# A change to a kernel

A Trainium2 kernel in raw Bass. Each change is traced through the code before it is run; then its result is given, and at the end why.

## The inputs

From the reference program:

~~~python
kernel_name = 'mk_prb_d1_jaxref_r8_79b53e'
~~~

The reference program's inputs, by name, type and shape:

~~~text
L0_attn_x: float32 [8, 256, 128]
L0_attn_norm_g: float32 [128]
L0_attn_norm_b: float32 [128]
L0_attn_Wq: float32 [128, 1024]
L0_attn_Wkv: float32 [128, 2048]
L0_attn_q_scale: float32 [64]
L0_attn_k_scale: float32 [64]
L0_attn_null_kv: float32 [16, 4, 64]
L0_attn_Wout: float32 [1024, 128]
L0_ffn_sg_w: float32 [256, 128]
L0_ffn_su_w: float32 [256, 128]
L0_ffn_sd_w: float32 [128, 256]
L0_ffn_router_w: float32 [8, 128]
L0_ffn_routing_bias: float32 [8]
L0_ffn_wg: float32 [8, 256, 128]
L0_ffn_wu: float32 [8, 256, 128]
L0_ffn_wd: float32 [8, 128, 256]
~~~

## The kernel

This version passes the check below. Parts that the changes do not touch are left out, as marked.

~~~python
from contextlib import ExitStack
import concourse.bass as bass
from concourse import mybir
F32 = mybir.dt.float32
F32R = mybir.dt.float32r
BF16 = mybir.dt.bfloat16
I32 = mybir.dt.int32
U32 = mybir.dt.uint32
ALU = mybir.AluOpType
ACT = mybir.ActivationFunctionType
AX = mybir.AxisListType
P = 128
BATCH, SEQ, DIM = 8, 256, 128
HEADS, DH, NNULL = 16, 64, 2
INNER = HEADS * DH
E, I, TOPK = 8, 256, 2
NT = BATCH * SEQ // P
TB = SEQ // P
PAIRS = HEADS // 2
# ... lines 20 to 28 left out
SLOT_TILES = NT * TOPK + E - 1
# ... lines 30 to 32 left out
RX, RY, RH = 8, 4, 4
RP = 6
def build(nc, a, out):
    with ExitStack() as ctx:
        def sb(name, shape, dt=F32):
            return ctx.enter_context(nc.sbuf_tensor(name, shape, dt))
        def sem(name):
            return ctx.enter_context(nc.semaphore(name))
        bank = [ctx.enter_context(nc.psum_tensor(f"bank{i}", [P, 512], F32)) for i in range(8)]
        xn_dram = nc.dram_tensor("norm_x", [NT * P, DIM], F32).ap()
# ... lines 43 to 52 stand in the diff
        ident = sb("ident", [P, P])
        tri = sb("tri", [P, P], BF16)
        ones = sb("ones", [P, P], BF16)
# ... lines 56 to 62 stand in the diff
        mhalf = sb("mhalf", [P, 64])
        rslope = sb("rslope", [P, HEADS])
        g_col, b_col = sb("g_col", [P, 1]), sb("b_col", [P, 1])
        arena_a = sb("arena_a", [P, HEADS * K1 + TB * INNER + PAIRS * SEQ])
        free_at = [0, NT * P, HEADS * K1, HEADS * K1 + NT * P]
        x_all, xc, sq0, xn1 = (arena_a[:, i:i + NT * P].rearrange("p (t d) -> p t d", d=DIM) for i in free_at)
        kT = arena_a[:, 0:PAIRS * K1].rearrange("p (c k) -> p c k", k=K1)
        qT = arena_a[:, HEADS * K1:HEADS * K1 + PAIRS * SEQ].rearrange("p (c q) -> p c q", q=SEQ)
        v = arena_a[:, HEADS * K1 + PAIRS * SEQ:HEADS * K1 + PAIRS * SEQ + TB * INNER].rearrange("p (t d) -> p t d", d=INNER)
        arena_b = sb("arena_b", [P, 11008])
        at = [0]
        def carve(n):
            at[0] += n
            return arena_b[:, at[0] - n:at[0]]
        raw_gu = carve(4 * E * P).rearrange("p (w g d) -> p w g d", w=2, d=DIM)
# ... lines 78 to 84 stand in the diff
        ktok = [carve(INNER) for _ in range(2)]
        qtok = [carve(INNER) for _ in range(2)]
        sqb = [carve(512) for _ in range(2)]
        loop_from = at[0]
        mth, mga = ([carve(I) for _ in range(2)] for _ in range(2))
        mh = [carve(I) for _ in range(RH)]
        my = [carve(DIM) for _ in range(RY)]
        at[0] = loop_from
        sim = [carve(KS) for _ in range(2)]
        prob = carve(RP * KS).rearrange("p (h k) -> p h k", k=KS)
        th = carve(I)
        hs = carve(2 * I).rearrange("p (c q) -> p c q", q=SEQ)
        xres = carve(TB * DIM).rearrange("p (t d) -> p t d", d=DIM)
        yg = [carve(TB * TOPK * DIM).rearrange("p (t c d) -> p t c d", c=TOPK, d=DIM),
              sb("yg_odd", [P, TB, TOPK, DIM])]
# ... lines 100 to 120 stand in the diff
        rden = sb("rden", [P, HEADS, TB])
        ssq = [sb(f"ssq{i}", [P, HEADS // 2]) for i in range(2)]
        ssm, rpow, rnorm = (sb(n, [P, 8, HEADS // 2]) for n in ("ssm", "rpow", "rnorm"))
        slot_now = [sb(f"slot_now{i}", [P, TB, TOPK], I32) for i in range(2)]
        w_now = [sb(f"w_now{i}", [P, TB, TOPK]) for i in range(2)]
        rw_raw, rwT = sb("rw_raw", [E, DIM]), sb("rwT", [P, E + 1])
# ... lines 127 to 132 left out
        lg, lth, pr, top, place = (three_d(NT, E) for _ in range(5))
        oh, pick = ([three_d(NT, E) for _ in range(TOPK)] for _ in range(2))
# ... lines 135 to 165 left out
        nk2, nv2 = sb("nk2", [32, 2, DH]), sb("nv2", [32, 2, DH])
        nvT = probT[1][0][:, 0:PAIRS * 36]
        S = {n: sem(n) for n in [
            "x_in0", "x_in1", "rw_in", "small_in", "gu_in", "d_in", "w_in", "o_in",
# ... lines 170 to 182 stand in the diff
        m_in = [sem(f"m_in{r}") for r in range(RX)]
        filled = [sem(f"side{i}_filled") for i in range(2)]
        left = [sem(f"side{i}_left") for i in range(2)]
        gath = [sem(f"gath{i}") for i in range(2)]
# ... lines 187 to 191 left out
        def staged(st, lag):
            return st - lag if 0 <= st - lag < SLOT_TILES else None
        def uses(r, ring):
            return len(range(r, SLOT_TILES, ring))
        side = [bank[5], bank[7]]
        def place_of(kind, i, b):
            return bank[i] if kind in ("tr", "v") and b < 0 else side[i]
# ... lines 199 to 209 left out
        PARTS = {"ahead": ("next",), "ready": ("next",), "first": ("next", "own"), "mid": ("next", "own", "prev"),
                 "last": ("own", "prev"), "drain": ("prev",)}
# ... lines 212 to 215 left out
        def count(part, i, until=HEADS):
            return sum(1 for job in part_jobs(part, i) if job[0] < until)
        def behind(part, b, s, lag):
            if s < lag:
                part, b, s = {"mid": "mid", "last": "mid", "drain": "last"}.get(part), b - 1, s + HEADS
            return [(part, b, job) for job in jobs(part, b, s - lag)] if part else []
# ... lines 222 to 234 left out
        def jobs(part, b, s):
            found = []
            for i in range(2):
                for job in part_jobs(part, i):
                    if job[0] != s:
                        continue
                    found.append((*job[2:], i, jobs_until(part, b, i, s)))
# ... lines 242 to 244 left out
        def head_at(part, s, lag):
            h = s - lag
            return h if (("own" if h >= 0 else "prev") in PARTS[part]) else None
        groups = [([raw_gu[:, w, 2 * e + c, :] for w in range(2) for c in range(2)],
# ... lines 249 to 262 stand in the diff
        def _(sync):
            xv = a["L0_attn_x"].rearrange("b (t p) d -> p (b t) d", p=P)
            sync.dma_start(x_all[:, 0:NT // 2, :], xv[:, 0:NT // 2, :]).then_inc(g.x_in0, 16)
            sync.dma_start(x_all[:, NT // 2:NT, :], xv[:, NT // 2:NT, :]).then_inc(g.x_in1, 16)
            for w, n in enumerate(("L0_ffn_wg", "L0_ffn_wu")):
                sync.dma_start(raw_gu[:, w], a[n].rearrange("e (c p) h -> p (e c) h", p=P)).then_inc(g.gu_in, 16)
            sync.dma_start(raw_d, a["L0_ffn_wd"].rearrange("e p i -> p e i")).then_inc(g.d_in, 16)
# ... lines 270 to 277 stand in the diff
            sync.dma_start(wo[:], a["L0_attn_Wout"].rearrange("(c p) d -> p c d", p=P)).then_inc(g.o_in, 16)
            def experts():
                for n in range(SLOT_TILES):
# ... lines 281 to 285 left out
            for b in range(BATCH):
                sync.wait_ge(g.fin, b + 1)
                sync.dma_start(xres, xb[bass.ds(b, 1)].rearrange("a p t d -> p (a t) d")).then_inc(g.res_in, 16)
                sync.wait_ge(g.fin, b + 2)
                sync.dma_start(ov[bass.ds(b, 1)].rearrange("a p t d -> p (a t) d"), z2).then_inc(g.stored, 16)
            sync.wait_ge(g.stored, 16 * (BATCH + 1))
        @block.gpsimd
        def _(pool):
# ... lines 294 to 324 left out
            for half in range(2):
                tt = slice(half * NT // 2, (half + 1) * NT // 2)
                pool.wait_ge(g.var_ready, half + 1)
                gp.tensor_tensor(rstd[0][:, tt], var[0][:, tt], mhalf[:, tt], ALU.pow).then_inc(g.rstd_ready, 1)
            tt = slice(NT // 2, NT)
            pool.wait_ge(g.xc1_ready, 2)
            pool.wait_ge(g.rstd_ready, 2)
            gp.tensor_tensor(xn1[:, tt, :], xc[:, tt, :], bc(rstd[0][:, tt], DIM), ALU.mult).then_inc(g.xn1b_ready, 1)
# ... lines 333 to 338 left out
            gp.tensor_scalar(var[1][:], var[1][:], 1.0 / DIM, LN_EPS, ALU.mult, ALU.add).then_inc(g.pchain, 1)
            pool.wait_ge(g.pchain, 4)
            gp.tensor_tensor(var[1][:], var[1][:], vsum[1][:], ALU.subtract).then_inc(g.pchain, 1)
# ... lines 342 to 349 left out
            pool.wait_ge(g.n_sm, 1)
            gp.tensor_tensor(nr[:], nsm[:], mhalf[0:32, 0:1], ALU.pow).then_inc(g.n_r, 1)
            def gather(n):
                if n >= RX:
                    pool.wait_ge(g.m_xps, n - RX + 1)
                pool.indirect_dma_start(mx_in[n % RX], None, xn_dram,
                                        bass.IndirectOffsetOnAxis(ap=tok[:, n:n + 1], axis=0)).then_inc(m_in[n % RX], 16)
            def norms(b, job):
                kind, c, w, t, i, n = job
                if kind == "kq":
                    j = nth(c, w, t)
                    nb = b + 1
                    pool.wait_ge(g.ssm_ready, 8 * nb + j + 1)
                    if w == 0:
                        gp.tensor_tensor(rnorm[:, j, :], ssm[:, j, :], mhalf[:, 0:HEADS // 2],
                                         ALU.pow).then_inc(g.r_ready, 1)
                    else:
                        gp.tensor_tensor(rpow[:, j, :], ssm[:, j, :], mhalf[:, 0:HEADS // 2],
                                         ALU.pow).then_inc(g.pw, 1)
                        pool.wait_ge(g.pw, 4 * nb + 2 * c + t + 1)
                        gp.tensor_tensor(rnorm[:, j, :], rpow[:, j, :], rslope[:, c * 8:c * 8 + 8],
                                         ALU.mult).then_inc(g.r_ready, 1)
            def scale_by_norm(b, job):
                kind, c, w, t, i, n = job
                if kind == "kq":
                    j = nth(c, w, t)
                    pool.wait_ge(g.r_ready, 8 * (b + 1) + j + 1)
# ... lines 377 to 401 stand in the diff
                        if job[0] == "kq":
                            pool.wait_ge(g.pn, TB * (HEADS * b + s))
                        scale_by_norm(job_b, job)
                    if h is not None and h % 2:
# ... lines 406 to 423 stand in the diff
                        gp.tensor_copy(w_now[b % 2][:], wts[:, bass.ds(b * TB, TB), :]).then_inc(g.now, 1)
                        pool.wait_ge(g.now, 2 * b + 2)
                        for t in range(TB):
                            for c in range(TOPK):
                                pool.indirect_dma_start(yg[b % 2][:, t, c, :], None, yg_dram,
                                                        bass.IndirectOffsetOnAxis(ap=slot_now[b % 2][:, t, c:c + 1], axis=0)
                                                        ).then_inc(gath[b % 2], 16)
            ahead = [found for s in range(AHEAD) for found in behind("ahead", -1, s, 1)]
            pool.wait_ge(g.tok_ready, 1)
            pool.wait_ge(g.xn_out, 16)
            for n in range(RX):
# ... lines 435 to 449 left out
            entry("drain", BATCH, range(DRAIN))
        @block.scalar
        def _(act):
            sc = nc.scalar
# ... lines 454 to 460 left out
            def split_group(n):
                srcs, dst, kind = groups[n]
                w = len(srcs) * P
# ... lines 464 to 472 stand in the diff
                sc.activation(sq0[:, tt, :], xc[:, tt, :], ACT.Square).then_inc(g.sq_ready, 1)
            def turned_out(i):
                act.wait_ge(g.t_ps, i + 1)
                cols = slice(i % 4 * 512, (i % 4 + 1) * 512)
                ps = bank[4 + i % 2][:]
                if i < 8:
                    sc.activation((xn2T if i < 4 else xn1T)[:, cols], ps, ACT.Copy).then_inc(g.t_ev, 1)
                else:
                    sc.activation(xn2T[:, cols], ps, ACT.Identity, scale=g_col[:, 0:1], bias=b_col[:, 0:1]).then_inc(g.t_ev, 1)
            act.wait_ge(g.rw_ps, 1)
            sc.activation(rwT[:, 0:E], bank[7][:, 0:E], ACT.Copy).then_inc(g.rw_ev, 1)
# ... lines 484 to 486 left out
            for i in range(1, 4):
                turned_out(i)
            act.wait_ge(g.lg_ready, 1)
# ... lines 490 to 507 stand in the diff
            act.wait_ge(g.kdim_ready, 1)
            sc.activation(nkT[:], bank[6][:, 256:288], ACT.Copy, scale=kdim[:, 0:1]).then_inc(g.nvT_ready, 1)
            for r, base_p in ((0, 0), (2, DH)):
                sc.activation(nvT[base_p:base_p + DH, :].rearrange("p (q c) -> p q c", c=36)[:, :, r:r + 2],
                              bank[6][base_p:base_p + DH, 288:320].rearrange("p (q c) -> p q c", c=4)[:, :, r:r + 2],
# ... lines 513 to 520 stand in the diff
                                  nkT[r, :].rearrange("p (q c) -> p q c", c=4)[:, :, 2 * half:2 * half + 2],
                                  ACT.Copy).then_inc(g.kt_null, 1)
            def side_out(part, b, job):
                kind, c, w, t, i, n = job
                nb = b + 1
                act.wait_ge(filled[i], n + 1)
                if kind == "kq":
                    j = nth(c, w, t)
                    if part != "ahead" or j >= 2:
                        act.wait_ge(g.ssm_ready, 8 * nb + j - 1)
                    sc.activation(sqb[j % 2], side[i][:], ACT.Square).then_inc(g.ksq, 1)
                    sc.activation((qtok if w else ktok)[t][:, c * 512:(c + 1) * 512], side[i][:], ACT.Copy).then_inc(left[i], 1)
                if kind == "tr":
                    if c == 0 and part != "ready":
# ... lines 535 to 537 left out
                    tt = slice(t * P, (t + 1) * P)
                    if w == 0:
                        ins = sc.activation(kT[:, 4 * c:4 * c + 4, NNULL + t * P:NNULL + (t + 1) * P],
                                            place_of(kind, i, b)[:].rearrange("p (q k) -> p q k", k=P), ACT.Copy,
                                            scale=kdim[:, 0:1])
                    else:
                        ins = sc.activation(qT[:, 4 * c:4 * c + 4, tt],
                                            place_of(kind, i, b)[:].rearrange("p (q k) -> p q k", k=P), ACT.Copy)
                    ins.then_inc(left[i], 1)
                if kind == "v":
                    if part == "ready":
                        act.wait_ge(g.xn_out, 16)
                    if c == 0 and part != "ready":
                        act.wait_ge(g.pvd, FOURS * b + FOURS // 2)
                    if c == 1 and part != "first":
                        act.wait_ge(g.pvd, FOURS * b)
                    sc.activation(v[:, t, c * 512:(c + 1) * 512], place_of(kind, i, b)[:], ACT.Copy).then_inc(left[i], 1)
                if kind == "sh":
                    if part != "first" or c:
# ... lines 557 to 564 stand in the diff
                for s in steps:
                    h = head_at(part, s, 5)
                    if h is not None and h % 4 == 3:
                        f = h // 4
                        act.wait_ge(g.pvd, FOURS * b + f + 1)
                        if part != "first" or f >= 2:
                            act.wait_ge(g.oread, FOURS * b + f - 1)
                        sc.activation(oT[f % 2][:], ofour[:], ACT.Copy).then_inc(g.oev, 1)
                    for job in behind(part, b, s, 1):
                        side_out(*job)
                    h = head_at(part, s, 3)
                    if h is not None and h % 2 == 1:
                        act.wait_ge(g.ptps, HEADS * b + h + 1)
                        if part != "first" or h >= 4:
                            act.wait_ge(g.pvd, FOURS * b + h // 4)
                        sc.activation(probT[1][h // 2 % 2][:], bank[3][:, 0:3 * P], ACT.Copy).then_inc(g.ptev_a, 1)
                    h = head_at(part, s, 1)
                    if h is not None:
                        if part != "first" or h >= RP:
                            act.wait_ge(g.ptps, HEADS * b + h - RP + 1)
                            act.wait_ge(g.pnc, 2 * (PAIRS * b + (h - RP) // 2 + 1))
# ... lines 586 to 592 left out
            def experts():
                for st in range(SLOT_TILES + 6):
                    n = staged(st, 6)
                    if n is not None:
# ... lines 597 to 599 left out
                        sc.activation(my[n % RY], bank[6 + n % 2][:, 0:DIM], ACT.Copy).then_inc(g.m_yev, 1)
                    n = staged(st, 0)
                    if n is not None:
# ... lines 603 to 605 left out
                        sc.activation(mxT[n % RH][:], bank[n % 2][:, 0:P], ACT.Copy).then_inc(g.m_xT, 1)
                    n = staged(st, 4)
                    if n is not None:
# ... lines 609 to 611 left out
                        sc.activation(mhT[n % 2][:], bank[4 + n % 2][:, 0:I], ACT.Copy).then_inc(g.m_hT, 1)
                    n = staged(st, 2)
                    if n is not None:
# ... lines 615 to 617 left out
                        sc.activation(mth[n % 2], bank[2 + n % 2][:, 0:I], ACT.Tanh, scale=0.5).then_inc(g.m_th, 1)
# ... lines 619 to 624 left out
            for b in range(1, BATCH - 1):
                entry("mid", b)
            entry("last", BATCH - 1)
            entry("drain", BATCH, range(DRAIN))
        @block.vector
        def _(dve):
            ve = nc.vector
            chain = [0]
            def link(ins):
                chain[0] += 1
                ins.then_inc(g.chain, 1)
                dve.wait_ge(g.chain, chain[0])
            def split_group(n):
                srcs, dst, kind = groups[n]
# ... lines 639 to 650 stand in the diff
                link(ve.reduce_sum(xsum[0][:, tt], x_all[:, tt, :], AX.X))
                link(ve.tensor_scalar(nmean[0][:, tt], xsum[0][:, tt], -1.0 / DIM, None, ALU.mult))
                ve.tensor_tensor(xc[:, tt, :], x_all[:, tt, :], bc(nmean[0][:, tt], DIM), ALU.add).then_inc(g.xc1_ready, 1)
            for half in range(2):
                tt = slice(half * NT // 2, (half + 1) * NT // 2)
                dve.wait_ge(g.sq_ready, half + 1)
                link(ve.reduce_sum(vsum[0][:, tt], sq0[:, tt, :], AX.X))
                ve.tensor_scalar(var[0][:, tt], vsum[0][:, tt], 1.0 / DIM, LN_EPS, ALU.mult, ALU.add).then_inc(g.var_ready, 1)
            dve.wait_ge(g.rstd_ready, 1)
            dve.wait_ge(g.xc1_ready, 2)
            tt = slice(0, NT // 2)
            ve.tensor_tensor(xn1[:, tt, :], xc[:, tt, :], bc(rstd[0][:, tt], DIM), ALU.mult).then_inc(g.xn1a_ready, 1)
# ... lines 663 to 665 left out
            ve.tensor_scalar(nsm[:], nss[:], L2_EPS2, None, ALU.max).then_inc(g.n_sm, 1)
            link(ve.tensor_scalar(kdim[:], qsc[:], SIM_SCALE, None, ALU.mult))
            ve.tensor_tensor(kdim[:], kdim[:], ksc[:], ALU.mult).then_inc(g.kdim_ready, 1)
            ve.tensor_copy(nv2[:, 0, :], nraw[:, 1, :]).then_inc(g.n2_ready, 1)
            ve.tensor_copy(nv2[:, 1, :], nraw[:, 1, :]).then_inc(g.n2_ready, 1)
# ... lines 671 to 679 left out
            for k in range(NT):
                last = ve.max(top[:, k, :], pr[:, k, :])
            link(last)
            for k in range(NT):
                last = ve.max_index(topi[:, k, :], top[:, k, :], pr[:, k, :])
# ... lines 685 to 688 left out
            for c in range(TOPK):
                last = ve.tensor_tensor(oh[c], front(iota_e[:], NT), bc(topf[:, :, c], E), ALU.is_equal)
# ... lines 691 to 711 left out
            ve.tensor_copy(slot[:], slotf[:]).then_inc(g.slots_ready, 1)
# ... lines 713 to 716 left out
            ve.scalar_tensor_tensor(out=lo_f[:], in0=hi_f[:], scalar=-float(P), in1=places, op0=ALU.mult,
                                    op1=ALU.add).then_inc(g.digits, 1)
            link(ve.tensor_tensor(sl_hi, front(iota_s[:], flat), bc(hi_f[:], SLOT_TILES), ALU.is_equal))
            ve.tensor_scalar(sl_val[:, :, 0, :], sl_hi, part_c[:, 0:1], None, ALU.mult).then_inc(g.hi_ready, 1)
            ve.tensor_tensor(sl_val[:, :, 1, :], sl_hi, bc(first_row[:].rearrange("p t k -> p (t k)"), SLOT_TILES),
                             ALU.mult).then_inc(g.hi_ready, 1)
            dve.wait_ge(g.digits, 1)
            for n in range(flat):
                ve.tensor_scalar(sl_lo[:, n, :], iota_l[:], lo_f[:, n:n + 1], None, ALU.is_equal).then_inc(g.lo_ready, 1)
            link(ve.tensor_tensor(cmp, bc(iota_s[:], E), front(tstart[:], SLOT_TILES), ALU.is_ge))
# ... lines 727 to 734 stand in the diff
            for i in range(2):
                ve.tensor_scalar(nk2[:, i, :], nraw[:, 0, :], nr[:, 0:1], None, ALU.mult).then_inc(g.n2_ready, 1)
# ... lines 737 to 753 stand in the diff
                kind, c, w, t, i, n = job
                nb = b + 1
                if kind == "sh":
                    dve.wait_ge(g.sh_th, 2 * b + c + 1)
                    ve.scalar_tensor_tensor(out=th, in0=th, scalar=1.0, in1=side[i][:, 0:SEQ],
                                            op0=ALU.add, op1=ALU.mult).then_inc(g.sh_a, 1)
                    dve.wait_ge(g.sh_a, 2 * b + c + 1)
# ... lines 761 to 772 stand in the diff
                    dve.wait_ge(g.ksq, 8 * nb + j + 1)
                    ve.reduce_sum(ssq[j % 2][:], sqb[j % 2].rearrange("p (h d) -> p h d", d=DH), AX.X).then_inc(g.red, 1)
                    dve.wait_ge(g.red, 8 * nb + j + 1)
                    if part != "ahead":
                        dve.wait_ge(g.r_ready, 8 * nb + j - 7)
                    ve.tensor_scalar(ssm[:, j, :], ssq[j % 2][:], L2_EPS2, None, ALU.max).then_inc(g.ssm_ready, 1)
            def row_maxima(part, b, s):
                h = head_at(part, s, 0)
                if h is not None:
                    dve.wait_ge(g.sps, HEADS * b + h + 1)
                    if part != "first" or h >= 2:
# ... lines 784 to 789 left out
            def entry(part, b, steps=range(HEADS)):
                whose = PARTS[part]
                nb = b + 1
                for s in steps:
                    h = head_at(part, s, 2)
                    if h is not None:
# ... lines 796 to 798 left out
                        for t, c in ((0, slice(0, K0)), (1, slice(K0, KS))):
                            pr = prob[:, (HEADS * b + h) % RP, c]
                            ve.tensor_scalar(pr, pr, rden[:, h % HEADS, t:t + 1], None, ALU.mult).then_inc(g.pn, 1)
# ... lines 802 to 818 left out
                    if s == 12 and "own" in whose:
                        dve.wait_ge(g.res_in, 16 * b + 16)
                        dve.wait_ge(gath[b % 2], 16 * TB * TOPK * (b // 2 + 1))
                        for k, (src, dst) in enumerate(((xres, z0), (z0, z1))):
                            if k == 1:
                                dve.wait_ge(g.zc, 2 * b + 1)
                            for tt in range(TB):
                                ins = ve.scalar_tensor_tensor(out=dst[:, tt, :], in0=yg[b % 2][:, tt, k, :],
                                                              scalar=w_now[b % 2][:, tt, k:k + 1], in1=src[:, tt, :],
                                                              op0=ALU.mult, op1=ALU.add)
                            ins.then_inc(g.zc, 1)
                    if s == 6 and "prev" in whose:
                        dve.wait_ge(g.oread, FOURS * b)
                        dve.wait_ge(g.zc, 2 * b)
                        dve.wait_ge(g.stored, 16 * b)
# ... lines 834 to 840 stand in the diff
                    if n is not None:
                        ps = bank[2 + n % 2]
                        dve.wait_ge(g.m_th, n + 1)
                        ve.scalar_tensor_tensor(out=mga[n % 2], in0=mth[n % 2], scalar=1.0, in1=ps[:, 0:I],
# ... lines 845 to 848 left out
                        ve.scalar_tensor_tensor(out=mh[n % RH], in0=mga[n % 2], scalar=0.5, in1=ps[:, I:2 * I],
# ... lines 850 to 853 left out
            entry("first", 0)
            for b in range(1, BATCH - 1):
                entry("mid", b)
            entry("last", BATCH - 1)
            entry("drain", BATCH, range(DRAIN))
# ... lines 859 to 868 stand in the diff
                    pe.wait_ge(g.gu_in, 32)
                if n == E:
                    pe.wait_ge(g.d_in, 64)
                if n >= EARLY:
                    pe.wait_ge(g.w_lo, n - EARLY + 1 - by_act(n - EARLY + 1))
                    pe.wait_ge(g.w_act, by_act(n - EARLY + 1))
                for i, src in enumerate(srcs):
                    ins = te.transpose(bank[n % EARLY][:, i * P:(i + 1) * P], src, ident[:])
                ins.then_inc(g.w_ps, 1)
            pe.wait_ge(g.consts, 6)
            pe.wait_ge(g.rw_in, 16)
            te.transpose(bank[7][:, 0:E], rw_raw[:], ident[0:E, 0:E]).then_inc(g.rw_ps, 1)
            def tokens_turned(i):
                if i >= 2:
                    pe.wait_ge(g.t_ev, i - 1)
                src = (xc, xn1, x_all)[i // 4]
                for j in range(4):
                    ins = te.transpose(bank[4 + i % 2][:, j * P:(j + 1) * P], src[:, 4 * (i % 4) + j, :], ident[:])
                ins.then_inc(g.t_ps, 1)
            def logits(i):
                pe.wait_ge(g.t_ev, i + 1)
                for k in range(4 * i, 4 * i + 4):
                    ins = te.matmul(bank[6][:, k * (E + 1):(k + 1) * (E + 1)], xn2T[:, k * P:(k + 1) * P], rwT[:],
                                    start=True, stop=True)
                ins.then_inc(g.lg_ps, 1)
# ... lines 894 to 913 left out
            te.matmul(bank[6][:, P:2 * P], ones[:], oo, start=True, stop=True).then_inc(g.rank_ps, 1)
# ... lines 915 to 921 left out
            pe.wait_ge(g.hi_ready, 2)
            for n in range(flat):
                if n % 8 == 0:
                    pe.wait_ge(g.lo_ready, n + 8)
                ins = te.matmul(bank[7][:, 0:2 * SLOT_TILES], sl_lo[:, n, :], sl_val[:, n, :, :].rearrange("p k n -> p (k n)"),
                                start=n == 0, stop=n == flat - 1)
            ins.then_inc(g.inv_ps, 1)
            for n in range(E, len(groups)):
                transpose_group(n)
            pe.wait_ge(g.n2_ready, 4)
            te.transpose(bank[6][:, 256:288], nk2[:].rearrange("p a d -> p (a d)"), ident[0:32, 0:32]).then_inc(g.n_ps, 1)
            te.transpose(bank[6][:, 288:320], nv2[:].rearrange("p a d -> p (a d)"), ident[0:32, 0:32]).then_inc(g.n_ps, 1)
            def nulls():
                pe.wait_ge(g.nvT_ready, 3)
                pe.wait_ge(g.o_in, 16)
                for p in range(PAIRS):
                    ins = te.matmul(bank[6][0:32, 320:320 + DIM], nvT[:, 32 * p:32 * p + 32], wo[:, p, :],
                                    start=p == 0, stop=p == PAIRS - 1)
# ... lines 940 to 945 stand in the diff
                kind, c, w, t, i, n = job
                nb = b + 1
                tt = slice(t * P, (t + 1) * P)
# ... lines 949 to 959 stand in the diff
                    for q in range(4):
# ... lines 961 to 974 stand in the diff
                        ins = te.transpose(side[i][0:32, k * P:(k + 1) * P], pnull[:, k, :], ident[:])
                ins.then_inc(filled[i], 1)
            def entry(part, b, steps=range(HEADS)):
                whose = PARTS[part]
                for s in steps:
                    todo = jobs(part, b, s)
                    h = head_at(part, s, 4)
                    if h is not None and h % 4 == 3:
                        f = h // 4
                        if part != "first" or f >= 1:
                            pe.wait_ge(g.oev, FOURS * b + f)
                        for p in (2 * f, 2 * f + 1):
                            o = p % 2 * SEQ
                            for half, evacuated in ((0, g.ptev_d), (1, g.ptev_a)):
# ... lines 989 to 991 left out
                                ins = te.matmul(ofour[r, o + P:o + SEQ], v[:, 1, hh * DH:(hh + 1) * DH], pT[:, SEQ:3 * P],
                                                start=False, stop=True)
                        ins.then_inc(g.pvd, 1)
                    h = head_at(part, s, 3)
                    if h is not None:
                        pe.wait_ge(g.pn, TB * (HEADS * b + h + 1))
                        if part != "first" or h >= 2:
                            pe.wait_ge(g.ptev_a if h % 2 else g.ptev_d, PAIRS * b + h // 2)
                        for k, c in enumerate((NNULL, K0 + NNULL, K0 + NNULL + P)):
                            ins = te.transpose(bank[2 + h % 2][:, k * P:(k + 1) * P], prob[:, (HEADS * b + h) % RP, c:c + P], ident[:])
                        ins.then_inc(g.ptps, 1)
                    h = head_at(part, s, 0)
                    if h is not None and h % 2 == 0:
                        if part != "first" or h >= 2:
                            pe.wait_ge(g.ttr, TB * (HEADS * b + h))
                        if h == 0 and part != "first":
                            for i, last in enumerate(LAST_TURNED):
                                pe.wait_ge(left[i], jobs_until("mid", b - 1, i, last + 1))
                        for q0, c0, c1 in ((0, 0, K0), (P, K0, KS)):
                            for half in range(2):
                                r = slice(half * DH, (half + 1) * DH)
                                ins = te.matmul(bank[half][:, c0:c1], qT[r, h // 2, q0:q0 + P], kT[r, h // 2, 0:c1 - c0],
                                                start=True, stop=True)
                        ins.then_inc(g.sps, 2)
                    if s == 13 and "own" in whose:
                        pe.wait_ge(g.sh_h, 2 * b + 2)
                        for c in range(2):
# ... lines 1019 to 1025 stand in the diff
                    if h is not None and h % 4 == 3:
                        f = h // 4
                        if f == 0:
                            if part != "first":
                                pe.wait_ge(g.fin, b + 1)
                            te.matmul(bank[6][:, 0:TB * DIM], nought[:, 0:P], nought[:], start=True, stop=False)
                        pe.wait_ge(g.oev, FOURS * b + f + 1)
                        for p in (2 * f, 2 * f + 1):
                            for t in range(TB):
                                q = p % 2 * SEQ + t * P
                                ins = te.matmul(rows(t), oT[f % 2][:, q:q + P], wo[:, p % PAIRS, :], start=False,
                                                stop=p == -1 and t == TB - 1)
                        ins.then_inc(g.oread, 1)
# ... lines 1039 to 1046 left out
            pe.wait_ge(g.slots_ready, 2)
            e_of = {0: expert_of(0)}
            pe.wait_ge(g.tok_ready, 1)
            entry("ahead", -1, range(AHEAD))
            nulls()
            def experts():
                for st in range(SLOT_TILES + 5):
                    n = staged(st, 0)
                    if n is not None:
                        pe.wait_ge(m_in[n % RX], 16 * (n // RX + 1))
                        if n >= 2:
                            pe.wait_ge(g.m_xT, n - 1)
                        te.transpose(bank[n % 2][:, 0:P], mx_in[n % RX], ident[:]).then_inc(g.m_xps, 1)
                    n = staged(st, 4)
                    if n is not None:
# ... lines 1062 to 1064 left out
                        if n == 1:
                            pe.wait_ge(left[0], count("ahead", 0))
                        for c in range(2):
                            ins = te.transpose(bank[4 + n % 2][:, c * P:(c + 1) * P], mh[n % RH][:, c * P:(c + 1) * P], ident[:])
                        ins.then_inc(g.m_hps, 1)
                    n = staged(st, 2)
                    if n is not None:
# ... lines 1072 to 1075 left out
                        te.matmul(bank[2 + n % 2][:], mxT[n % RH][:], w, start=True, stop=True).then_inc(g.m_gups, 1)
# ... lines 1077 to 1079 left out
                    if n is not None:
# ... lines 1081 to 1088 left out
                        for c in range(2):
                            cc = slice(c * P, (c + 1) * P)
                            ins = te.matmul(bank[6 + n % 2][:, 0:DIM], mhT[n % 2][:, cc], w[:, cc], start=c == 0, stop=c == 1)
# ... lines 1092 to 1123 left out
~~~

## The check

Each version is built for the chip and then run in the instruction-level simulator with its race detector on. The run must end, and the outputs must be finite and agree with the reference within bounds. A version can fail by a data race, a semaphore race, a deadlock, NaN or inf, wrong values, a read of memory that it has not written, or a refusal by the build. The simulator fills memory that was never written with NaN and refuses most reads of bytes that still belong to an earlier tile. The race detector takes semaphore waits and drains, with what follows from them, as order. Queue order serves between TensorE's matmuls and transposes, except in the row-tile case below; on another engine it does not order a compute instruction's write after an earlier compute instruction's read, whatever the distance. It also counts as data races, when nothing orders them, two engines on one PSUM bank and 32-partition quadrant, reads included; two matmuls from different row tiles of one tiling mode into one bank and quadrant; and two Pool instructions in which different Q7 cores both read or both write the same 16 partitions, the cores being counted from each operand's start partition. A wait on an engine's compute instruction covers its earlier compute instructions. Most reads of SBUF or PSUM bytes last written under another tensor's name are refused, padding included.

## Change 1, to the kernel above

~~~diff
--- before.py
+++ after.py
@@ -43,10 +43,10 @@
         yg_dram = nc.dram_tensor("slot_y", [SLOTS, DIM], F32).ap()
         xn1T = sb("xn1T", [P, NT * P])
         xn2T = sb("xn2T", [P, NT * P])
-        wq = [sb("wq_hi", [P, INNER], F32R), sb("wq_lo", [P, INNER], F32R)]
-        wkv = [sb("wkv_hi", [P, 2 * INNER], F32R), sb("wkv_lo", [P, 2 * INNER], F32R)]
+        wq = sb("wq", [P, INNER])
+        wkv = sb("wkv", [P, 2 * INNER])
         wo = sb("wo", [P, PAIRS, DIM])
-        sgu = [sb("sgu_hi", [P, 2 * I], F32R), sb("sgu_lo", [P, 2 * I], F32R)]
+        sgu = sb("sgu", [P, 2 * I])
         sd = sb("sd", [P, 2, DIM])
         egu = sb("egu", [P, E, 2 * I])
         ed = sb("ed", [P, E, 2 * DIM])
@@ -56,7 +56,7 @@
         nought = sb("nought", [P, TB * DIM], BF16)
         bias = sb("bias", [P, KS])
         kdim = sb("kdim", [P, 1])
-        unull = sb("unull", [96, DIM], F32R)
+        unull = sb("unull", [32, DIM])
         wts = sb("wts", [P, NT, TOPK])
         slot = sb("slot", [P, NT, TOPK], I32)
         tile_expert = sb("tile_expert", [P, SLOT_TILES], I32)
@@ -78,7 +78,6 @@
         raw_d = carve(E * I).rearrange("p (e i) -> p e i", i=I)
         raw_sgu = carve(4 * P).rearrange("p (w c d) -> p w c d", w=2, d=DIM)
         raw_sd = carve(I)
-        raw_w = carve(3 * INNER)
         mx_in = [carve(DIM) for _ in range(RX)]
         assert at[0] <= 11008
         at[0] = 0
@@ -100,21 +99,12 @@
         z0, z1, z2 = (carve(TB * DIM).rearrange("p (t d) -> p t d", d=DIM) for _ in range(3))
         assert at[0] <= 11008
         probT = [[sb(f"probT{half}_{i}", [P, 3 * P]) for i in range(2)] for half in range(2)]
-        arena_r = sb("arena_r", [P, 2048], F32R)
-        rt = [0]
-        def carve_r(n):
-            rt[0] += n
-            return arena_r[:, rt[0] - n:rt[0]]
-        xs1, xs2 = ([[carve_r(SEQ), carve_r(SEQ)]] for _ in range(2))
         mxT = [sb(f"mxT{i}", [P, P]) for i in range(RH)]
         mhT = [sb(f"mhT{i}", [P, I]) for i in range(2)]
-        rt[0] = 4 * SEQ
-        for ring in (xs1, xs2):
-            ring.append([carve_r(SEQ), carve_r(SEQ)])
         oT_all = sb("oT", [P, 4 * SEQ])
         oT = [oT_all[:, i * 2 * SEQ:(i + 1) * 2 * SEQ] for i in range(2)]
         ofour = bank[4]
-        pnT = sb("pnT", [96, SEQ], F32R)
+        pnT = sb("pnT", [32, SEQ])
         pnull = sb("pnull", [P, TB, HEADS * NNULL])
         nmx = sb("nmx", [P, HEADS, TB])
         den = sb("den", [P, HEADS, TB])
@@ -170,13 +160,13 @@
             "consts", "poolc", "xc1_ready", "sq_ready", "var_ready", "rstd_ready", "xn1a_ready", "xn1b_ready", "xn2_ready",
             "nm2_ready", "pchain",
             "t_ps", "t_ev", "rw_ps", "rw_ev", "lg_ps", "lg_ready", "lth_ready", "ohs_ready", "rank_ps",
-            "chain", "slots_ready", "digits", "hi_ready", "lo_ready", "inv_ps", "tok_ready", "xn_out", "w_ps", "w_hi", "w_lo", "w_act", "wraw_hi", "wraw_lo",
-            "n_sm", "n_r", "n2_ready", "n_ps", "nvT_ready", "u_ps", "un_hi", "un_ready", "kdim_ready", "kt_null",
+            "chain", "slots_ready", "digits", "hi_ready", "lo_ready", "inv_ps", "tok_ready", "xn_out", "w_ps", "w_lo", "w_act",
+            "n_sm", "n_r", "n2_ready", "n_ps", "nvT_ready", "u_ps", "un_ready", "kdim_ready", "kt_null",
             "m_xps", "m_xT", "m_gups", "m_th", "m_ga", "m_h", "m_hps", "m_hT", "m_yps", "m_yev",
-            "xhi", "xlo", "ksq", "red", "ssm_ready", "pw", "r_ready", "kqn",
+            "ksq", "red", "ssm_ready", "pw", "r_ready", "kqn",
             "sh_th", "sh_a", "sh_h",
             "sps", "ttr", "exp", "rd", "pn", "ptps", "ptev_a", "ptev_d", "pvd", "oev", "oread",
-            "pnc", "pn_hi", "pn_lo", "zc", "fin", "stored", "res_in", "passed", "now",
+            "pnc", "pn_out", "zc", "fin", "stored", "res_in", "passed", "now",
         ]}
         g = type("Sems", (), S)
         block = ctx.enter_context(nc.Block())
@@ -249,14 +239,12 @@
                    [egu[:, e, :]], "act") for e in range(E)]
         groups += [([raw_d[:, e, c * P:(c + 1) * P] for e in (e2, e2 + 1) for c in range(2)],
                     [ed[:, e2:e2 + 2, :].rearrange("p e n -> p (e n)")], "act") for e2 in range(0, E, 2)]
-        groups += [([raw_sgu[:, w, c, :] for w in range(2) for c in range(2)], [t[:] for t in sgu], "d"),
+        groups += [([raw_sgu[:, w, c, :] for w in range(2) for c in range(2)], [sgu[:]], "d"),
                    ([raw_sd[:, c * P:(c + 1) * P] for c in range(2)],
                     [sd[:].rearrange("p c d -> p (c d)")], "d")]
         EARLY = 4
         def by_act(n):
             return sum(1 for _, _, kind in groups[:n] if kind == "act")
-        def splits(n):
-            return sum(1 for _, dst, _ in groups[:n] if len(dst) == 2)
         def settled(eng):
             eng.sem_inc(g.passed, 1)
         @block.sync
@@ -270,8 +258,8 @@
             for w, n in enumerate(("L0_ffn_sg_w", "L0_ffn_su_w")):
                 sync.dma_start(raw_sgu[:, w], a[n].rearrange("(c p) h -> p c h", p=P)).then_inc(g.d_in, 16)
             sync.dma_start(raw_sd, a["L0_ffn_sd_w"]).then_inc(g.d_in, 16)
-            sync.dma_start(raw_w[:, 0:INNER], a["L0_attn_Wq"]).then_inc(g.w_in, 16)
-            sync.dma_start(raw_w[:, INNER:3 * INNER], a["L0_attn_Wkv"]).then_inc(g.w_in, 16)
+            sync.dma_start(wq[:], a["L0_attn_Wq"]).then_inc(g.w_in, 16)
+            sync.dma_start(wkv[:], a["L0_attn_Wkv"]).then_inc(g.w_in, 16)
             sync.wait_ge(g.xn1a_ready, 1)
             sync.wait_ge(g.xn1b_ready, 1)
             sync.dma_start(xn_dram.rearrange("(t p) d -> p t d", p=P), xn1).then_inc(g.xn_out, 16)
@@ -377,25 +365,10 @@
                     pool.wait_ge(left[i], n + 1)
                     rows = (qtok if w else ktok)[t][:, c * 512:(c + 1) * 512].rearrange("p (h d) -> p h d", d=DH)
                     gp.tensor_tensor(rows, rows, bc(rnorm[:, j, :], DH), ALU.mult).then_inc(g.kqn, 1)
-            def split_for_queries(n):
-                xs, cols = xs2[n % 2], bass.ds(n * SEQ, SEQ)
-                gp.tensor_copy(xs[0], xn2T[:, cols]).then_inc(g.xhi, 1)
-                pool.wait_ge(g.xhi, 2 * n + 1)
-                gp.tensor_tensor(xs[1], xn2T[:, cols], xs[0].bitcast(F32), ALU.subtract).then_inc(g.xlo, 1)
             def entry(part, b, steps=range(HEADS)):
                 whose = PARTS[part]
                 nb = b + 1
                 for s in steps:
-                    if s == 0 and part == "first":
-                        split_for_queries(1)
-                    if s == 1 and "next" in whose and part != "ready":
-                        for _, _, (kind, c, w, t, i, n) in (x for lag in range(1, HEADS) for x in behind(part, b, s, lag)):
-                            if (kind, c) == ("sh", 1):
-                                pool.wait_ge(filled[i], n + 1)
-                        xs, cols = xs1[nb % 2], bass.ds(nb * SEQ, SEQ)
-                        gp.tensor_copy(xs[0], xn1T[:, cols]).then_inc(g.xhi, 1)
-                        pool.wait_ge(g.xhi, 2 * nb + 2)
-                        gp.tensor_tensor(xs[1], xn1T[:, cols], xs[0].bitcast(F32), ALU.subtract).then_inc(g.xlo, 1)
                     h = head_at(part, s, 2)
                     for _, job_b, job in (behind(part, b, s, 1) if part != "ahead" else []):
                         norms(job_b, job)
@@ -406,18 +379,13 @@
                         p = h // 2
                         pool.wait_ge(g.pn, TB * (HEADS * b + h + 1))
                         if p == 0 and part != "first":
-                            pool.wait_ge(g.pn_hi, 2 * b)
+                            pool.wait_ge(g.pn_out, b)
                         settled(pool)
                         q = p % PAIRS
                         two = prob[:, (HEADS * b + h) % RP - 1:(HEADS * b + h) % RP + 1, :]
                         for t, c0 in ((0, 0), (1, K0)):
                             gp.tensor_copy(pnull[:, t, 4 * q:4 * q + 4].rearrange("p (h n) -> p h n", n=2),
                                            two[:, :, c0:c0 + NNULL]).then_inc(g.pnc, 1)
-                    if s == 3 and "next" in whose and nb + 1 < BATCH:
-                        for _, _, (kind, c, w, t, i, n) in (x for lag in range(1, HEADS) for x in behind(part, b, s, lag)):
-                            if (kind, c, w, t) == ("kq", 1, 1, 1) and part != "first":
-                                pool.wait_ge(filled[i], n + 1)
-                        split_for_queries(nb + 1)
                     if s == 6 and "own" in whose:
                         pool.wait_ge(g.fin, b)
                         gp.tensor_copy(slot_now[b % 2][:], slot[:, bass.ds(b * TB, TB), :]).then_inc(g.now, 1)
@@ -464,9 +432,6 @@
                 if kind == "act":
                     act.wait_ge(g.w_ps, n + 1)
                     sc.activation(dst[0], bank[n % EARLY][:, 0:w], ACT.Copy).then_inc(g.w_act, 1)
-                if len(dst) == 2:
-                    act.wait_ge(g.w_ps, n + 1)
-                    sc.activation(dst[0], bank[n % EARLY][:, 0:w], ACT.Copy).then_inc(g.w_hi, 1)
             def squares(half):
                 tt = slice(half * NT // 2, (half + 1) * NT // 2)
                 act.wait_ge(g.xc1_ready, half + 1)
@@ -490,18 +455,11 @@
             sc.activation(lth, lg, ACT.Tanh, scale=0.5).then_inc(g.lth_ready, 1)
             for i in range(4, 8):
                 turned_out(i)
-            sc.activation(xs1[0][0], xn1T[:, 0:SEQ], ACT.Copy).then_inc(g.xhi, 1)
             for n in range(EARLY):
                 split_group(n)
-            act.wait_ge(g.w_in, 32)
-            sc.activation(wq[0][:], raw_w[:, 0:INNER], ACT.Copy).then_inc(g.wraw_hi, 1)
-            sc.activation(wkv[0][:], raw_w[:, INNER:3 * INNER], ACT.Copy).then_inc(g.wraw_hi, 1)
             act.wait_ge(g.small_in, 16 * 8)
             for i in range(8, 12):
                 turned_out(i)
-                if i == 8:
-                    act.wait_ge(g.t_ev, 9)
-                    sc.activation(xs2[0][0], xn2T[:, 0:SEQ], ACT.Copy).then_inc(g.xhi, 1)
             for n in range(EARLY, len(groups)):
                 split_group(n)
             act.wait_ge(g.n_ps, 2)
@@ -513,8 +471,7 @@
                               ACT.Copy).then_inc(g.nvT_ready, 1)
             def nulls():
                 act.wait_ge(g.u_ps, 1)
-                for r in (0, 32):
-                    sc.activation(unull[r:r + 32, :], bank[6][0:32, 320:320 + DIM], ACT.Copy).then_inc(g.un_hi, 1)
+                sc.activation(unull[:], bank[6][0:32, 320:320 + DIM], ACT.Copy).then_inc(g.un_ready, 1)
                 for half in range(2):
                     r = slice(half * DH, half * DH + DH)
                     sc.activation(kT[r, :, 0:NNULL],
@@ -557,8 +514,9 @@
                         act.wait_ge(g.sh_h, 2 * b + c)
                     sc.activation(th, side[i][:, 0:SEQ], ACT.Tanh, scale=0.5).then_inc(g.sh_th, 1)
                 if kind == "pn":
-                    for r in (0, 64):
-                        sc.activation(pnT[r:r + 32, :], side[i][0:32, 0:SEQ], ACT.Copy).then_inc(g.pn_hi, 1)
+                    sc.activation(pnT[:], side[i][0:32, 0:SEQ], ACT.Copy).then_inc(g.pn_out, 1)
+                    act.wait_ge(g.pn_out, b)
+                    act.sem_inc(left[i], 1)
             def entry(part, b, steps=range(HEADS)):
                 whose = PARTS[part]
                 nb = b + 1
@@ -639,12 +597,8 @@
                 w = len(srcs) * P
                 if kind == "act":
                     return
-                if len(dst) == 1:
-                    dve.wait_ge(g.w_ps, n + 1)
-                    ve.tensor_copy(dst[0], bank[n % EARLY][:, 0:w]).then_inc(g.w_lo, 1)
-                    return
-                dve.wait_ge(g.w_hi, splits(n + 1))
-                ve.tensor_tensor(dst[1], bank[n % EARLY][:, 0:w], dst[0].bitcast(F32), ALU.subtract).then_inc(g.w_lo, 1)
+                dve.wait_ge(g.w_ps, n + 1)
+                ve.tensor_copy(dst[0], bank[n % EARLY][:, 0:w]).then_inc(g.w_lo, 1)
             for half, arrived in ((0, g.x_in0), (1, g.x_in1)):
                 tt = slice(half * NT // 2, (half + 1) * NT // 2)
                 dve.wait_ge(arrived, 16)
@@ -727,8 +681,6 @@
             link(ve.reduce_sum(tef[:], cmp, AX.X))
             link(ve.tensor_scalar(tef2[:], tef[:], -1.0, None, ALU.add))
             ve.tensor_copy(tile_expert[:], tef2[:]).then_inc(g.slots_ready, 1)
-            dve.wait_ge(g.xhi, 1)
-            ve.tensor_tensor(xs1[0][1], xn1T[:, 0:SEQ], xs1[0][0].bitcast(F32), ALU.subtract).then_inc(g.xlo, 1)
             for n in range(EARLY):
                 split_group(n)
             dve.wait_ge(g.n_r, 1)
@@ -737,17 +689,8 @@
             dve.wait_ge(g.inv_ps, 1)
             link(ve.reduce_sum(tok_f[:], bank[7][:, 0:2 * SLOT_TILES].rearrange("p (k n) -> p n k", k=2), AX.X))
             ve.tensor_copy(tok[:], tok_f[:]).then_inc(g.tok_ready, 1)
-            dve.wait_ge(g.xhi, 2)
-            ve.tensor_tensor(xs2[0][1], xn2T[:, 0:SEQ], xs2[0][0].bitcast(F32), ALU.subtract).then_inc(g.xlo, 1)
             for n in range(EARLY, len(groups)):
                 split_group(n)
-            dve.wait_ge(g.wraw_hi, 2)
-            ve.tensor_tensor(wq[1][:], raw_w[:, 0:INNER], wq[0][:].bitcast(F32), ALU.subtract).then_inc(g.wraw_lo, 1)
-            ve.tensor_tensor(wkv[1][:], raw_w[:, INNER:3 * INNER], wkv[0][:].bitcast(F32), ALU.subtract).then_inc(g.wraw_lo, 1)
-            def nulls():
-                dve.wait_ge(g.un_hi, 2)
-                ve.tensor_tensor(unull[64:96, :], bank[6][0:32, 320:320 + DIM], unull[0:32, :].bitcast(F32),
-                                 ALU.subtract).then_inc(g.un_ready, 1)
             dve.sem_inc(g.fin, 1)
             dve.sem_inc(g.stored, 16)
             def side_out(part, b, job):
@@ -761,12 +704,6 @@
                     ve.scalar_tensor_tensor(out=hs[:, c, :], in0=th, scalar=0.5, in1=side[i][:, SEQ:2 * SEQ],
                                             op0=ALU.mult, op1=ALU.mult).then_inc(g.sh_h, 1)
                     dve.wait_ge(g.sh_h, 2 * b + c + 1)
-                    dve.sem_inc(left[i], 1)
-                if kind == "pn":
-                    dve.wait_ge(g.pn_hi, 2 * b)
-                    ve.tensor_tensor(pnT[32:64, :], side[i][0:32, 0:SEQ], pnT[0:32, :].bitcast(F32),
-                                     ALU.subtract).then_inc(g.pn_lo, 1)
-                    dve.wait_ge(g.pn_lo, b)
                     dve.sem_inc(left[i], 1)
                 if kind == "kq":
                     j = nth(c, w, t)
@@ -834,7 +771,6 @@
                         ve.tensor_tensor(z2, bank[6][:, 0:TB * DIM].rearrange("p (t d) -> p t d", d=DIM), z1,
                                          ALU.add).then_inc(g.fin, 1)
             entry("ahead", -1, range(AHEAD))
-            nulls()
             def experts():
                 for st in range(SLOT_TILES + 2):
                     n = staged(st, 2)
@@ -859,10 +795,6 @@
         @block.tensor
         def _(pe):
             te = nc.tensor
-            def three(dst, lhs, rhs, first, last):
-                te.matmul(dst, lhs[0], rhs[0], start=first, stop=False)
-                te.matmul(dst, lhs[1], rhs[0], start=False, stop=False)
-                return te.matmul(dst, lhs[0], rhs[1], start=False, stop=last)
             def transpose_group(n):
                 srcs, _, _ = groups[n]
                 if n == 0:
@@ -940,6 +872,8 @@
                 ins.then_inc(g.u_ps, 1)
             pe.wait_ge(g.w_lo, len(groups) - by_act(len(groups)))
             pe.wait_ge(g.w_act, by_act(len(groups)))
+            pe.wait_ge(g.t_ev, 12)
+            pe.wait_ge(g.w_in, 32)
             def rows(t):
                 return bank[6][:, t * DIM:(t + 1) * DIM]
             def side_job(job, b):
@@ -949,11 +883,9 @@
                 if n > 0:
                     pe.wait_ge(left[i], n)
                 if kind == "kq":
-                    if isinstance(b, int) and b < 0:
-                        pe.wait_ge(g.wraw_lo, 2 - w)
-                    pe.wait_ge(g.xlo, 2 if isinstance(b, int) and b < 0 else 2 * nb + 2 - w)
-                    ins = three(side[i][:], [x[:, tt] for x in (xs2 if w else xs1)[nb % 2]],
-                                [x[:, c * 512:(c + 1) * 512] for x in (wq if w else wkv)], True, True)
+                    q = nb * SEQ + t * P
+                    ins = te.matmul(side[i][:], (xn2T if w else xn1T)[:, q:q + P], (wq if w else wkv)[:, c * 512:(c + 1) * 512],
+                                    start=True, stop=True)
                 if kind == "tr":
                     src = (qtok if w else ktok)[t]
                     pe.wait_ge(g.kqn, 8 * (b if c else nb) + nth(c, w, t) + 1)
@@ -961,14 +893,13 @@
                         p = 4 * c + q
                         ins = te.transpose(place_of(kind, i, b)[:, q * P:(q + 1) * P], src[:, p * P:(p + 1) * P], ident[:])
                 if kind == "v":
-                    pe.wait_ge(g.xlo, 2 * (b if c else nb) + 2)
-                    ins = three(place_of(kind, i, b)[:], [x[:, tt] for x in xs1[(b if c else nb) % 2]],
-                                [x[:, INNER + c * 512:INNER + (c + 1) * 512] for x in wkv], True, True)
+                    q = (b if c else nb) * SEQ + t * P
+                    ins = te.matmul(place_of(kind, i, b)[:], xn1T[:, q:q + P], wkv[:, INNER + c * 512:INNER + (c + 1) * 512],
+                                    start=True, stop=True)
                 if kind == "sh":
-                    pe.wait_ge(g.xlo, 2 * b + 2)
                     for gu in range(2):
-                        ins = three(side[i][:, gu * SEQ:(gu + 1) * SEQ],
-                                    [x[:, (2 * gu + c) * P:(2 * gu + c + 1) * P] for x in sgu], xs1[b % 2], True, True)
+                        ins = te.matmul(side[i][:, gu * SEQ:(gu + 1) * SEQ], sgu[:, (2 * gu + c) * P:(2 * gu + c + 1) * P],
+                                        xn1T[:, b * SEQ:(b + 1) * SEQ], start=True, stop=True)
                 if kind == "pn":
                     pe.wait_ge(g.pnc, 2 * PAIRS * b)
                     for k in range(TB):
@@ -1019,7 +950,7 @@
                             for t in range(TB):
                                 te.matmul(rows(t), hs[:, c, t * P:(t + 1) * P], sd[:, c, :], start=False, stop=False)
                     if s == 5 and "prev" in whose:
-                        pe.wait_ge(g.pn_lo, b)
+                        pe.wait_ge(g.pn_out, b)
                         for t in range(TB):
                             te.matmul(rows(t), pnT[:, t * P:(t + 1) * P], unull[:], start=False, stop=False)
                     h = head_at(part, s, 6)
~~~

### Trace

Step 1. The diff hunk by hunk.
- wq, wkv and sgu change from F32R hi/lo pairs to single F32 tensors.
- unull shrinks from [96, DIM] F32R to [32, DIM] F32.
- `raw_w = carve(3 * INNER)` leaves the first layout of arena_b, so `mx_in`, carved after it, moves down.
- arena_r with the xs1/xs2 rings goes, and pnT becomes [32, SEQ] F32.
- Semaphores w_hi, wraw_hi, wraw_lo, un_hi, xhi, xlo, pn_hi and pn_lo go. pn_out is new.
- sgu's group gets one destination, and `splits` goes.
- The sync queue loads Wq and Wkv straight into wq and wkv under w_in.
- Pool loses `split_for_queries`, the xs1 split and their `filled` waits. Its pnull guard becomes `pn_out, b`.
- ACT loses the hi copies. Its nulls write unull once, and its pn job writes pnT once and raises left[i].
- DVE loses the lo subtractions, its nulls and its pn job.
- PE loses `three` and the xlo/wraw_lo waits, gains waits `t_ev, 12` and `w_in, 32`, and uses single matmuls. The s == 5 matmul waits on pn_out.

Step 2. Operand legality. kq now multiplies F32 xn2T or xn1T by F32 wq or wkv into `side[i][:]`, 512 fp32 columns, one bank. sh writes 256 columns twice into one bank, each matmul with start and stop. The second start clears bits over the bank but not data, and the first half is already complete, so nothing is lost. The pn matmul contracts over 32 partitions, with both pnT and unull starting at partition 0. All are F32 on both sides, as the printed `wo` and `oT` matmul is.

Step 3. Who writes the new operands before the first read? wq and wkv come from two DMAs of 16 each, and `pe.wait_ge(g.w_in, 32)` stands before `entry("ahead", -1, ...)`. xn1T and the final xn2T come from `turned_out(4..11)`, each raising t_ev, and `pe.wait_ge(g.t_ev, 12)` closes that. sgu is written by DVE under w_lo, and the wait `g.w_lo, len(groups) - by_act(len(groups))` covers it.

Step 4. pn counts. The job is done once per finished batch. In entry b = 1 the transposes wait `pnc, 2 * PAIRS * 1`, and ACT copies and raises pn_out to 1. It then waits pn_out >= 1 and raises left[i]. PE at s == 5 waits pn_out >= 1. In a middle entry b = 4 all numbers are 4, and in the drain b = 8 they are 8. Pool's guard in entry b, `pn_out, b`, asks for the copy made in that same entry, the same event that `pn_hi, 2 * b` named. Could ACT overwrite pnT while the last matmul still reads it? ACT waits `filled[i], n + 1`, an increment by a PE transpose issued after that matmul, and a wait on an engine's compute instruction covers its earlier compute instructions. That suspicion does not hold.

Step 5. unull. ACT writes it after u_ps with un_ready, incremented once. The PE wait on it is not in a printed line, but pn_out is raised by a later ACT instruction, and the s == 5 matmul waits pn_out. The read is ordered.

Step 6. Does removing xlo open a gap elsewhere? ktok and qtok are rescaled by Pool after left and read by PE under kqn, and both remain. ssm keeps `r_ready, 8 * nb + j - 7`. pnull keeps pnc. The removed Pool `filled` waits protected writes to xs rings that no longer exist. Nothing printed is left uncovered.

Step 7. The moved carve. Question: what does mx_in now share in arena_b? First layout, in fp32 columns: raw_gu is 4 * 8 * 128 = 4096, so 0..4096. raw_d adds 2048 to 6144, raw_sgu 512 to 6656, raw_sd 256 to 6912. Before, raw_w filled 6912..9984 and mx_in 9984..11008. Now mx_in fills 6912..7936, eight slots of 128.
Second layout from 0: ktok 2 * 1024 to 2048, qtok to 4096, sqb 2 * 512 to 5120. That is `loop_from`. mth takes 5120..5632, mga 5632..6144, mh 4 * 256 to 7168, my 4 * 128 to 7680.
So mh[3] is 6912..7168, which is mx_in[0] and mx_in[1]. my[0] is 7168..7296, exactly mx_in[2], and my[1], my[2], my[3] are mx_in[3], [4], [5]. Before the change the loop's buffers ended at 7680 and mx_in began at 9984, so they were disjoint.

Step 8. Are those uses live together? All of them serve the expert tiles, with SLOT_TILES = 16 * 2 + 7 = 39. Pool's `gather(n)` writes `mx_in[n % RX]` for n >= 8 after only `pool.wait_ge(g.m_xps, n - RX + 1)`. Gather 8 goes to mx_in[0] once tile 0 is transposed. DVE writes mh[3] for tile 3 with `out=mh[n % RH]`, after tile 3's gate product. PE then transposes `mh[n % RH]` for tile 3 at its step 7, and tile 8 is transposed from mx_in[0] at step 8, after `m_in[0] >= 32`. Gather 8 may land any time after PE's step 0, and DVE's write falls between.

Step 9. Does some wait order them? Pool's printed wait for gather 8 names only m_xps >= 1, an early PE event that implies nothing of DVE's mh[3]. The only printed reader of the gather's completion is PE's `m_in` wait at step 8, which comes after mh[3] was written and read. Lines 435 to 449 and DVE's waits at 845 to 848 are left out. Ordering by them would need a wait tied to this overlap, though in the passing layout there was none.

Step 10. The same for my. ACT writes my[0] for tile 0 from bank 6 at its stage 6, and it must then leave for yg_dram. Gather 10 into mx_in[2] waits only m_xps >= 3, met at PE step 2, and PE waits its arrival at step 10. If the gather lands first, ACT's copy destroys tile 10's rows. If it lands after, it may destroy tile 0's result before its store. With a prefetch ring of eight against a result ring of four the conflict recurs through all 39 tiles, so wrong values would follow as well.

Step 11. Remaining places. wq, wkv, sgu and the removed arena_r free space, so the build has no space trouble. `assert at[0] <= 11008` holds at 7936 and does not notice overlap between layouts. All carves are slices of arena_b, so a stale-name refusal does not arise.

Step 12. Weighing. The numerics, the pn handover and the new PE waits close. The fault is the shift of mx_in onto mh[3] and my: DMA writes of gathers 8 and later against DVE and ACT writes and their readers, with no printed wait between. The race detector should report that before values are compared. Forecast: a data race in the expert loop, with corrupted tiles as the second-ranked symptom.

Verdict before the run: it fails with a data race (chance of passing: 4 in 100).

### Result

The version failed with a data race.

~~~text
RaceCondition: Single-core race (core 0)
WRITE(arena_b) without proper synchronization with prior op READ(arena_b) which is PE instruction #195, but this WRITE is only synchronized with PE instructions through #172. The current op is SDMA packets on SWDGE queue 0 (qPoolDynamic) engines 0,1,2,3,4,5,6,7,8,9,10,11,12,13,14,15 (#8 on engine 0).
Prior Instruction I-6060 :  PE Matmult wait:S[m_hT]>=2 out=[dt.float32@bank5_set:[[512, 128], [1, 128]]] in=[dt.float32@ident_set:[[128, 128], [1, 128]], dt.float32@arena_b_set+6912:[[11008, 128], [1, 128]]] start_tensor_calc=True stop_tensor_calc=True is_transpose=True tile_size=(128, 128) tile_position=(0, 0) 
Current Instruction I-324 :  PL DMACopy out=[dt.float32@arena_b_set+6912:[[11008, 128], [1, 128]]] in=[dt.float32@norm_x_set:[[128, 2048], [1, 128]], dt.int32@tok_set+8:[[39, 128], [1, 1]], R[Pool_last_index_322]] queue=qPoolDynamic mode=Copy oob_is_err=True cce_op=AluOpType.bypass single_packet=False ant_dge_precooked=False  update:S[m_in0]+=16
~~~

## Trying a fix

Steps 7 to 9 found this fault. `arena_b_set+6912` is both `mx_in[0]`, which gather 8 (`tok_set+8`, `m_in0`) writes, and `mh[3]`, which PE #195 transposes into bank 5. The repair restores disjoint addresses; starting `mx_in` at 9984 also clears `my`.

~~~diff
--- before.py
+++ after.py
@@ -79,4 +79,5 @@
         raw_sgu = carve(4 * P).rearrange("p (w c d) -> p w c d", w=2, d=DIM)
         raw_sd = carve(I)
+        at[0] = 11008 - RX * DIM
         mx_in = [carve(DIM) for _ in range(RX)]
         assert at[0] <= 11008
~~~

The eight slots again fill 9984 to 11008, as in the passing version, above the expert buffers that end at 7680, and `assert at[0] <= 11008` holds exactly. `raw_w` stays removed and `arena_b` keeps its size. The remaining risk is a fault that the first race hid: the 32-partition `pnT` and `unull` matmul into bank 6, or an order that the removed `xlo` waits supplied. The printed handovers close, so passing is likely. Chance of passing: 86 in 100.

The patched version passed the check.

The run confirms that with the slots at 9984 to 11008 the check finds no fault; the patched version was not run on a chip. The patch cures the overlap and adds no wait. It gives up no part of the change, only columns 6912 to 9984 of the first layout, which stay unused. The one edit also moves the slots off `my`, and the printed code shows no other place to mend.

## Why change 1 failed

The rule that decides the case: a DMA write into bytes that an engine still has to read needs an order after that read, and a wait met by an earlier PE event gives none. The rule comes from the message and the code. In the first kernel the same gather and wait stand. Separate columns protected them.

A chip would be exposed too: the Trainium skill's page "DMA: Bandwidth & Descriptors" says that any semaphore wait for a DMA happens on the issuing sequencer before dispatch, and no printed wait there ties the gather to `mh[3]`. It could replace `mh[3]` before PE reads it, or have its rows overwritten by DVE. Corruption on a chip: not run.

The trace in hindsight. Steps 7 and 8 decided it and hold: the recounted columns, and the pair of gather 8 and tile 3.

Step 10 is false in "the conflict recurs through all 39 tiles". Slots 6 and 7 occupy 7680..7936, beyond `my`; of the 31 gathers from 8 to 38, 24 go into overlapped slots.

Step 9 rested partly on left-out lines; the message settles that no ordering reached PE #195. Its claim that an order from those lines "would need a wait tied to this overlap" is too strong: a wait placed for another purpose could have supplied the order as well. The patched version keeps the pn handover and the single matmuls of steps 2 to 5, which settles those for the simulator only.

To carry over. When a buffer is removed from, added to or resized in a bump-allocated arena that is laid out several times over the same bytes, recompute the columns of everything carved after it, and compare them with the buffers of the other layouts that are live at the same time.
